# A change to a kernel

A Trainium2 kernel in Tile for eight cores. Each change is traced through the code before it is run; then its result is given, and at the end why.

## The inputs

From the reference program:

~~~python
kernel_name = 'mk_xattn_ffn_d1_seqx_r8_16c7c4'
~~~

The reference program's inputs, by name, type and shape, before any split over the cores:

~~~text
x: bfloat16 [4, 256, 256]
ctx_1024: bfloat16 [4, 256, 128]
L0_xattn_in_proj_w: bfloat16 [256, 128]
L0_xattn_conv_w: bfloat16 [256, 1, 4]
L0_xattn_conv_b: bfloat16 [256]
L0_xattn_x_proj_w: bfloat16 [40, 256]
L0_xattn_dt_proj_w: bfloat16 [256, 8]
L0_xattn_dt_proj_b: bfloat16 [256]
L0_xattn_A_log: bfloat16 [256, 16]
L0_xattn_D: bfloat16 [256]
L0_ffn_gate_w: bfloat16 [256, 16]
L0_ffn_expert_bias: bfloat16 [16]
L0_ffn_shared_gate_w: bfloat16 [256, 128]
L0_ffn_shared_up_w: bfloat16 [256, 128]
L0_ffn_shared_down_w: bfloat16 [128, 256]
L0_ffn_experts_gate_up: bfloat16 [16, 256, 256]
L0_ffn_experts_down: bfloat16 [16, 128, 256]
~~~

## The kernel

This version passes the check below.

~~~python
from concourse import bass, mybir
from concourse.libnrt import get_dma_mask_from_physical, PhysicalAddress, logical_to_physical_core_id
BF = mybir.dt.bfloat16
F32 = mybir.dt.float32
AF = mybir.ActivationFunctionType
OP = mybir.AluOpType
EN = mybir.EngineType
def input_shard_spec():
    b = ("core_a", "core_b")
    return {
        "x": (b, "hbm", None),
        "ctx_1024": (b, None, None),
        "L0_xattn_dt_proj_w": ("hbm", None),
        "L0_xattn_dt_proj_b": ("hbm",),
        "L0_xattn_A_log": ("hbm", None),
        "L0_xattn_D": ("hbm",),
    }
def _phys(rank_on_chip, arm):
    first = arm.logical - arm.logical % 8
    return logical_to_physical_core_id(first + rank_on_chip, arm.node_id_4 & 1, trn_type="TRN2")
def kernel(tc, ins, outs):
    nc = tc.nc
    out = outs[0]
    V, S, T, G = nc.vector, nc.scalar, nc.tensor, nc.gpsimd
    w = {k[3:]: v for k, v in ins.items() if k.startswith("L0_")}
    order = {EN.PE, EN.Activation, EN.DVE, EN.Pool, EN.SP}
    with (
        tc.sbuf_pool(name="sb", bufs=1) as P,
        tc.sbuf_pool(name="rot", bufs=3) as R,
        tc.psum_pool(name="psb", bufs=6) as PB,
        tc.psum_pool(name="psa", bufs=1) as PA,
        tc.manual_schedule(engines=order),
    ):
        def bank(shape, dtype=F32):
            return PB.tile(shape, dtype, name="bank", tag="b")
        idt = P.tile([128, 128], BF, name="idt")
        G.memset(idt[:], 1.0)
        G.affine_select(out=idt[:], in_=idt[:], compare_op=OP.is_equal, fill=0.0, base=0,
                        pattern=[[-1, 128]], channel_multiplier=1)
        X = P.tile([128, 2, 128], BF, name="X")
        GA = P.tile([128, 3, 256], BF, name="GA")
        GB = P.tile([128, 4, 256], BF, name="GB")
        junk = P.tile([128, 512], BF, name="junk")
        V.memset(junk[:], 0.0)
        V.memset(GA[:].bitcast(mybir.dt.uint32), 0)
        V.memset(GB[:].bitcast(mybir.dt.uint32), 0)
        xin = P.tile([128, 2, 260], BF, name="xin")
        V.memset(xin[:, :, 0:3], 0.0)
        dA = P.tile([128, 3, 2, 256], F32, name="dA")
        V.memset(dA[:, :, :, 0:1], 0.0)
        def dummy(n, width=512):
            t = bank([128, 512])
            for _ in range(n):
                T.matmul(t[:, 0:width], lhsT=junk[:, 0:128], rhs=junk[:, 0:width], start=True, stop=True)
        cw = P.tile([128, 2, 4], BF, name="cw")
        inp = P.tile([128, 2, 128], BF, name="inp")
        ctx = P.tile([128, 2, 128], BF, name="ctx")
        xp = P.tile([40, 256], BF, name="xp")
        x = P.tile([128, 256], BF, name="x")
        dtw = P.tile([128, 8], BF, name="dtw")
        cb = P.tile([128, 2], BF, name="cb")
        dtb = P.tile([128, 1], BF, name="dtb")
        alog = P.tile([16, 128], BF, name="alog")
        dsk = P.tile([128, 1], BF, name="dsk")
        gw = P.tile([128, 2, 16], BF, name="gw")
        eb = P.tile([128, 16], BF, name="eb")
        wgu = P.tile([128, 17, 2, 256], BF, name="wgu")
        wdn = P.tile([128, 17, 256], BF, name="wdn")
        nc.sync.dma_start(ctx[:], ins["ctx_1024"].rearrange("o (c p) m -> p (o c) m", p=128))
        S.dma_start(inp[:], w["xattn_in_proj_w"].rearrange("(c p) m -> p c m", p=128))
        S.preload_act_table_set("silu_and_others")
        nc.sync.dma_start(cw[:], w["xattn_conv_w"].rearrange("(c p) o k -> p c (o k)", p=128))
        nc.sync.dma_start(xp[:], w["xattn_x_proj_w"][:, :])
        nc.sync.dma_start(dtw[:], w["xattn_dt_proj_w"][:, :])
        nc.sync.dma_start(cb[:], w["xattn_conv_b"].rearrange("(c p) -> p c", p=128), allow_slow_non_contiguous=True)
        nc.sync.dma_start(x[:], ins["x"].rearrange("o p d -> p (o d)"))
        nc.sync.dma_start(dtb[:], w["xattn_dt_proj_b"].rearrange("(p o) -> p o", o=1))
        nc.sync.dma_start(alog[:], w["xattn_A_log"].rearrange("(g e) n -> g (e n)", e=8))
        nc.sync.dma_start(dsk[:], w["xattn_D"].rearrange("(p o) -> p o", o=1))
        nc.sync.dma_start(gw[:], w["ffn_gate_w"].rearrange("(c p) e -> p c e", p=128))
        nc.sync.dma_start(eb[:], w["ffn_expert_bias"][:].partition_broadcast(128))
        nc.sync.dma_start(wgu[:, 16, :, 0:128], w["ffn_shared_gate_w"].rearrange("(c p) j -> p c j", p=128))
        nc.sync.dma_start(wgu[:, 16, :, 128:256], w["ffn_shared_up_w"].rearrange("(c p) j -> p c j", p=128))
        for e in range(0, 16, 4):
            nc.sync.dma_start(wgu[:, e:e + 4], w["ffn_experts_gate_up"][e:e + 4].rearrange("e (c p) j -> p e c j", p=128))
        nc.sync.dma_start(wdn[:, 16], w["ffn_shared_down_w"][:, :])
        for e in range(0, 16, 8):
            nc.sync.dma_start(wdn[:, e:e + 8], w["ffn_experts_down"][e:e + 8].rearrange("e p d -> p e d"))
        with tc.collective(replica_groups=[list(range(8))], shared_outs=[X[:], GA[:], GB[:]], sems=3) as cc:
            s_x, s_a, s_b = cc.sems
            mh = P.tile([128, 1], F32, name="mh")
            G.memset(mh[:], -0.5)
            pid = V.partition_id()
            h = pid % 2
            dg = P.tile([128, 2, 4, 128], BF, name="dg")
            G.tensor_tensor(dg[:, 1], idt[:].unsqueeze(1).to_broadcast([128, 4, 128]),
                            cw[:, 1].unsqueeze(2).to_broadcast([128, 4, 128]), OP.mult)
            rep = P.tile([128, 16 * 8, 16], BF, name="rep")
            G.tensor_copy(rep[:], idt[:].unsqueeze(2).to_broadcast([128, 128, 16]))
            repf = rep[:].rearrange("p (g e) n -> p g (e n)", g=16)
            red = P.tile([128, 248], BF, name="red")
            G.memset(red[:], 1.0)
            G.affine_select(out=red[:], in_=red[:], compare_op=OP.is_ge, fill=0.0, base=16 * 120,
                            pattern=[[-16, 248]], channel_multiplier=1)
            G.affine_select(out=red[:], in_=red[:], compare_op=OP.is_ge, fill=0.0, base=-16 * 120 + 15,
                            pattern=[[16, 248]], channel_multiplier=-1)
            dD = P.tile([128, 128], BF, name="dD")
            G.tensor_tensor(dD[:], idt[:], dsk[:].to_broadcast([128, 128]), OP.mult)
            dummy(4)
            dummy(1, 128)
            psc = bank([128, 256], BF)
            for j in range(2):
                T.transpose(psc[:, j * 128:(j + 1) * 128], ctx[:, j], idt[:])
            dummy(1, 256)
            psi = bank([128, 256], BF)
            for j in range(2):
                T.transpose(psi[:, j * 128:(j + 1) * 128], inp[:, j], idt[:])
            cT = P.tile([128, 256], BF, name="cT")
            V.tensor_copy(cT[:], psc[:])
            iT = P.tile([128, 256], BF, name="iT")
            S.copy(iT[:], psi[:])
            cwf = P.tile([128, 4], F32, name="cwf")
            V.tensor_copy(cwf[:], cw[:, 0])
            for k in range(2):
                V.tensor_scalar(dg[:, 0, k], idt[:], cwf[:, k:k + 1], None, OP.mult)
            dummy(1)
            dummy(1, 128)
            pxi = []
            for c in range(2):
                pxi.append(bank([128, 256]))
                T.matmul(pxi[c][:], lhsT=iT[:, c * 128:(c + 1) * 128], rhs=cT[:], start=True, stop=True)
            S.copy(xin[:, 0, 3:259], pxi[0][:])
            for k in range(2, 4):
                V.tensor_scalar(dg[:, 0, k], idt[:], cwf[:, k:k + 1], None, OP.mult)
            V.tensor_copy(xin[:, 1, 3:259], pxi[1][:])
            psd = bank([8, 128], BF)
            T.transpose(psd[:], dtw[:], idt[:])
            dtT = P.tile([8, 128], BF, name="dtT")
            S.copy(dtT[:], psd[:])
            psv = []
            for c in range(2):
                psv.append(bank([128, 256]))
                for k in range(4):
                    T.matmul(psv[c][:], lhsT=dg[:, c, k], rhs=xin[:, c, k:k + 256], start=(k == 0), stop=(k == 3))
            st = P.tile([128, 6], F32, name="st")
            V.bn_stats(st[:], x[:])
            mv = P.tile([128, 2], F32, name="mv")
            V.bn_aggr(mv[:], st[:])
            zr = P.tile([128, 5], F32, name="zr")
            G.tensor_scalar(zr[:, 0:1], mv[:, 1:2], 1e-5, None, OP.add)
            G.tensor_tensor(zr[:, 1:2], zr[:, 0:1], mh[:], OP.pow)
            G.tensor_tensor(zr[:, 2:3], zr[:, 1:2], mv[:, 0:1], OP.mult)
            G.tensor_scalar(zr[:, 3:5], zr[:, 1:3], -1.0, None, OP.mult)
            u = P.tile([128, 2, 256], BF, name="u")
            for c in range(2):
                S.activation(u[:, c], psv[c][:], AF.Silu, bias=cb[:, c:c + 1])
            S.preload_act_table_set("natural_log_exp_and_others")
            pxd = bank([128, 2, 128])
            for j in range(2):
                T.matmul(pxd[:, j], lhsT=xp[0:8, j * 128:(j + 1) * 128], rhs=dtT[:], start=True, stop=True)
            pst = bank([128, 2, 48], BF)
            for j in range(2):
                T.transpose(pst[:, j, 0:40], xp[:, j * 128:(j + 1) * 128], idt[0:40, 0:40])
            psl = bank([128, 16], BF)
            T.transpose(psl[:], alog[:], idt[0:16, 0:16])
            xdt = P.tile([128, 2, 128], BF, name="xdt")
            V.tensor_copy(xdt[:], pxd[:])
            xBC = P.tile([128, 2, 2, 8, 16], BF, name="xBC")
            for c in range(2):
                V.tensor_copy(xBC[:, c, 0], pst[:, c, 8:24].unsqueeze(1).to_broadcast([128, 8, 16]))
            psdt = bank([128, 256])
            for c in range(2):
                T.matmul(psdt[:], lhsT=xdt[:, c], rhs=u[:, c], start=(c == 0), stop=(c == 1))
            psBC = [bank([128, 256]) for _ in range(2)]
            def mmBC(i):
                for c in range(2):
                    T.matmul(psBC[i][:], lhsT=xBC[:, c, i].rearrange("p e n -> p (e n)"), rhs=u[:, c],
                             start=(c == 0), stop=(c == 1))
            mmBC(0)
            psx = PA.tile([128, 2, 128], BF, name="psx", tag="res")
            for c in range(2):
                T.transpose(psx[:, c], x[:, c * 128:(c + 1) * 128], idt[:])
            mn = P.tile([128, 256], F32, name="mn")
            V.tensor_scalar(mn[:], psdt[:], dtb[:], 40.0, OP.add, OP.min)
            al = P.tile([128, 16], F32, name="al")
            V.tensor_copy(al[:], psl[:])
            vb = P.tile([128, 256], BF, name="vb")
            V.tensor_scalar(vb[:], psdt[:], dtb[:], None, OP.add)
            for c in range(2):
                V.tensor_copy(xBC[:, c, 1], pst[:, c, 24:40].unsqueeze(1).to_broadcast([128, 8, 16]))
            mmBC(1)
            uo = u[:, bass.ds(h, 1)].rearrange("p o l -> p (o l)")
            uown = P.tile([128, 256], BF, name="uown")
            V.tensor_copy(uown[:], uo)
            BC = P.tile([128, 2, 256], BF, name="BC")
            S.activation(mn[:], mn[:], AF.Exp)
            ea = P.tile([128, 16], F32, name="ea")
            S.activation(ea[:], al[:], AF.Exp)
            lnb = P.tile([128, 256], BF, name="lnb")
            S.activation(lnb[:], mn[:], AF.Ln, bias=1.0)
            dd = P.tile([128, 2, 256], BF, name="dd")
            V.tensor_tensor(dd[:, 0], vb[:], lnb[:], OP.max)
            nA = P.tile([128, 16], F32, name="nA")
            V.tensor_scalar(nA[:], ea[:], -1.0, None, OP.mult)
            V.tensor_tensor(dd[:, 1], dd[:, 0], uown[:], OP.mult)
            V.tensor_copy(BC[:, 0], psBC[0][:])
            Md = P.tile([128, 2, 128], BF, name="Md")
            G.memset(Md[:, 1], -1.0 / 256.0)
            G.tensor_scalar(Md[:, 0], idt[:], -1.0 / 256.0, None, OP.add)
            onb = P.tile([128, 128], BF, name="onb")
            G.memset(onb[:], 1.0)
            gwh = P.tile([128, 2, 16], BF, name="gwh")
            G.tensor_scalar(gwh[:], gw[:], -0.5, None, OP.mult)
            ebf = P.tile([128, 16], F32, name="ebf")
            G.tensor_scalar(ebf[:], eb[:], 2.0, None, OP.mult)
            zt = P.tile([128, 256], F32, name="zt")
            G.tensor_scalar(zt[:], x[:], zr[:, 1:2], zr[:, 2:3], OP.mult, OP.subtract)
            py = PA.tile([128, 256], F32, name="py", tag="acc")
            prs, scs, bus, sts = {}, {}, {}, {}
            def both(i):
                return BC[:, i].unsqueeze(1).to_broadcast([128, 2, 256])
            def do_rep(q):
                prs[q] = [bank([128, 2, 256]) for _ in range(2)]
                for i in range(2):
                    for j in range(2):
                        T.matmul(prs[q][i][:, j], lhsT=repf[:, 2 * q + j], rhs=dd[:, i], start=True, stop=True)
            def do_dur(q):
                dur = R.tile([128, 2, 256], BF, name="dur")
                S.copy(dur[:], prs[q][1][:])
                bus[q] = R.tile([128, 2, 256], BF, name="bu", bufs=4)
                G.tensor_tensor(bus[q][:], dur[:], both(0), OP.mult)
            def do_exp(q, js=(0, 1)):
                for j in js:
                    S.activation(dA[:, q % 3, j, 1:256], prs[q][0][:, j, 1:256], AF.Exp,
                                 scale=nA[:, 2 * q + j:2 * q + j + 1])
            def do_scan(q):
                sts[q] = R.tile([128, 2, 256], BF, name="st_")
                V.tensor_tensor_scan(sts[q][:].rearrange("p j l -> p (j l)"),
                                     dA[:, q % 3].rearrange("p j l -> p (j l)"),
                                     bus[q][:].rearrange("p j l -> p (j l)"), 0.0, OP.mult, OP.add)
            on_pool = (5,)
            def do_c(q):
                scs[q] = R.tile([128, 2, 256], BF, name="sc_")
                (G if q in on_pool else V).tensor_tensor(scs[q][:], sts[q][:], both(1), OP.mult)
            def do_red(q):
                for j in range(2):
                    g = 2 * q + j
                    T.matmul(py[:], lhsT=red[:, 120 - 8 * g:248 - 8 * g], rhs=scs[q][:, j], start=False,
                             stop=(q == 7 and j == 1))
            do_rep(0)
            do_rep(1)
            bus[0] = R.tile([128, 2, 256], BF, name="bu", bufs=4)
            sts[0] = R.tile([128, 2, 256], BF, name="st_")
            scs[0] = R.tile([128, 2, 256], BF, name="sc_")
            do_exp(0, (0,))
            for j in range(2):
                V.tensor_tensor(bus[0][:, j], prs[0][1][:, j], BC[:, 0], OP.mult)
            T.matmul(py[:], lhsT=dD[:], rhs=uown[:], start=True, stop=False)
            do_dur(1)
            do_exp(0, (1,))
            do_exp(1)
            do_rep(2)
            do_dur(2)
            V.tensor_tensor_scan(sts[0][:, 0], dA[:, 0, 0], bus[0][:, 0], 0.0, OP.mult, OP.add)
            V.tensor_copy(BC[:, 1], psBC[1][:])
            V.tensor_tensor_scan(sts[0][:, 1], dA[:, 0, 1], bus[0][:, 1], 0.0, OP.mult, OP.add)
            for j in range(2):
                V.tensor_tensor(scs[0][:, j], sts[0][:, j], BC[:, 1], OP.mult)
            do_rep(3)
            xT = P.tile([128, 2, 128], BF, name="xT")
            cm = P.tile([128, 16], F32, name="cm")
            ze = P.tile([128, 256], F32, name="ze")
            sz = P.tile([128, 256], F32, name="sz")
            late = None
            for q in range(1, 8):
                if q + 1 < 8:
                    do_exp(q + 1)
                if q + 2 < 8:
                    do_dur(q + 2)
                if q == 3:
                    S.copy(xT[:], psx[:])
                if q == 7:
                    S.activation(ze[:], x[:], AF.Exp, scale=zr[:, 3:4], bias=zr[:, 2:3])
                    S.activation(ze[:], ze[:], AF.Ln, bias=1.0)
                    S.activation(ze[:], ze[:], AF.Exp, scale=-1.0)
                    S.preload_act_table_set("silu_and_others")
                if q + 3 < 8:
                    do_rep(q + 3)
                if q > 4:
                    dummy(2)
                do_scan(q)
                if q - 1 in on_pool:
                    do_c(q - 1)
                    late = q - 1
                    continue
                if q > 1:
                    do_c(q - 1)
                if late is not None:
                    do_red(late)
                    late = None
                do_red(q - 1)
            G.tensor_tensor(sz[:], zt[:], ze[:], OP.mult)
            do_c(7)
            if late is not None:
                do_red(late)
            do_red(7)
            snd = P.tile([128, 128], BF, name="snd")
            oth = bass.ds((1 - h) * 128, 128)
            own = bass.ds(h * 128, 128)
            V.tensor_tensor(snd[:], py[:, oth], sz[:, oth], OP.mult)
            V.tensor_tensor(X[:, bass.ds(h, 1)].rearrange("p o l -> p (o l)"), py[:, own], sz[:, own], OP.mult)
            for arm in tc.SwitchCoreId([EN.Pool], n=512):
                me = arm.pa
                hh = me.phys & 1
                to = PhysicalAddress.from_phys(me.phys ^ 1)
                cc.remote_dma(X[:, hh], snd[:], remote_sem=s_x, pid=to.pnc, routing_id=to.rid,
                              dma_engine_mask=get_dma_mask_from_physical(me.phys, to.phys))
            px = [bank([128, 128]) for _ in range(2)]
            for c in range(2):
                for k in range(2):
                    T.matmul(px[c][:], lhsT=Md[:, c ^ k], rhs=xT[:, k], start=(k == 0), stop=False)
            pl = bank([128, 16])
            for k in range(2):
                T.matmul(pl[:], lhsT=xT[:, k], rhs=gwh[:, k], start=(k == 0), stop=False)
            x1 = PA.tile([128, 256], F32, name="x1", tag="res")
            T.matmul(x1[:], lhsT=idt[:], rhs=x[:], start=True, stop=False)
            pcm = bank([128, 16])
            for c in range(2):
                T.matmul(pcm[:], lhsT=onb[:], rhs=gwh[:, c], start=(c == 0), stop=(c == 1))
            S.copy(cm[:], pcm[:])
            dummy(3)
            cc.wait_inc(s_x, 16, acquire=[X[:]])
            for c in range(2):
                for k in range(2):
                    T.matmul(px[c][:], lhsT=Md[:, c ^ k], rhs=X[:, k], start=False, stop=(k == 1))
            for c in range(2):
                T.matmul(x1[:, c * 128:(c + 1) * 128], lhsT=X[:, c], rhs=idt[:], start=False, stop=(c == 1))
            for k in range(2):
                T.matmul(pl[:], lhsT=X[:, k], rhs=gwh[:, k], start=False, stop=(k == 1))
            xb = P.tile([128, 2, 128], BF, name="xb")
            V.tensor_copy(xb[:, 0], px[0][:])
            S.copy(xb[:, 1], px[1][:])
            st2 = P.tile([128, 6], F32, name="st2")
            V.bn_stats(st2[:], x1[:])
            mv2 = P.tile([128, 2], F32, name="mv2")
            V.bn_aggr(mv2[:], st2[:])
            r = P.tile([128, 2], F32, name="r")
            G.tensor_scalar(r[:, 0:1], mv2[:, 1:2], 1e-5, None, OP.add)
            G.tensor_tensor(r[:, 1:2], r[:, 0:1], mh[:], OP.pow)
            rr = r[:, 1:2]
            nl = P.tile([128, 16], F32, name="nl")
            V.scalar_tensor_tensor(nl[:], cm[:], mv2[:, 0:1], pl[:], OP.mult, OP.subtract)
            sg = P.tile([128, 16], F32, name="sg")
            S.activation(sg[:], nl[:], AF.Tanh, scale=rr)
            sel = P.tile([128, 16], F32, name="sel")
            m8 = P.tile([128, 8], F32, name="m8")
            cbu = P.tile([128, 16], F32, name="cbu")
            cs = P.tile([128, 1], F32, name="cs")
            cr = P.tile([128, 16], F32, name="cr")
            dgc = P.tile([128, 17, 128], BF, name="dgc")
            po = PA.tile([128, 256], F32, name="po", tag="acc")
            xs = P.tile([128, 256], F32, name="xs")
            units = [[e, e + 1] for e in range(0, 14, 2)] + [[14, 15], [16]]
            NU = len(units)
            pgs, sls, hss, hts = {}, {}, {}, {}
            def do_gu(i):
                es = units[i]
                n = len(es)
                pgs[i] = bank([128, 2, 256])
                for c in range(2):
                    T.matmul(pgs[i][:, 0:n], lhsT=xb[:, c], rhs=wgu[:, es[0]:es[0] + n, c],
                             start=(c == 0), stop=(c == 1))
            def do_silu(i):
                n = len(units[i])
                sls[i] = R.tile([128, 2, 128], BF, name="sl", bufs=5)
                S.activation(sls[i][:, 0:n], pgs[i][:, 0:n, 0:128], AF.Silu, scale=rr)
            def do_mul(i):
                n = len(units[i])
                hss[i] = R.tile([128, 2, 128], BF, name="hs", bufs=5)
                V.tensor_tensor(hss[i][:, 0:n], pgs[i][:, 0:n, 128:256], sls[i][:, 0:n], OP.mult)
            def do_tr(i):
                n = len(units[i])
                pt = bank([128, 2, 128])
                for k, e in enumerate(units[i]):
                    T.matmul(pt[:, k], lhsT=hss[i][:, k], rhs=dgc[:, e], start=True, stop=True)
                hts[i] = R.tile([128, 2, 128], BF, name="ht")
                if i == NU - 1:
                    V.tensor_copy(hts[i][:, 0:n], pt[:, 0:n])
                else:
                    S.copy(hts[i][:, 0:n], pt[:, 0:n])
            def do_down(i):
                for k, e in enumerate(units[i]):
                    T.matmul(po[:], lhsT=hts[i][:, k], rhs=wdn[:, e], start=(e == 0), stop=(e == 16))
            ahead = 5
            for i in range(ahead):
                do_gu(i)
                do_silu(i)
            V.tensor_tensor(sel[:], sg[:], ebf[:], OP.add)
            V.tensor_scalar(sg[:], sg[:], 0.5, 0.5, OP.mult, OP.add)
            V.max(m8[:], sel[:])
            V.scalar_tensor_tensor(cbu[:], sel[:], m8[:, 1:2], sg[:], OP.is_ge, OP.mult, accum_out=cs[:])
            do_mul(0)
            for e in range(6, 16, 2):
                G.tensor_tensor(dgc[:, e:e + 2], idt[:].unsqueeze(1).to_broadcast([128, 2, 128]),
                                cbu[:, e:e + 2].unsqueeze(2).to_broadcast([128, 2, 128]), OP.mult)
            for i in range(3):
                for e in units[i]:
                    V.tensor_scalar(dgc[:, e], idt[:], cbu[:, e:e + 1], None, OP.mult)
                do_mul(i + 1)
            V.tensor_scalar(cs[:], cs[:], 1e-20, None, OP.add)
            do_mul(4)
            V.tensor_scalar(dgc[:, 16], idt[:], cs[:], None, OP.mult)
            V.reciprocal(cr[:, 0:1], cs[:])
            V.tensor_tensor(cr[:, 1:2], cr[:, 0:1], rr, OP.mult)
            for i in range(NU + 2):
                if i < NU:
                    do_tr(i)
                if i == 0:
                    S.copy(xs[:], x1[:])
                if i + ahead < NU:
                    do_gu(i + ahead)
                    do_silu(i + ahead)
                    do_mul(i + ahead)
                if i >= 2:
                    do_down(i - 2)
            ob = P.tile([128, 256], BF, name="ob")
            V.scalar_tensor_tensor(ob[:], po[:], cr[:, 1:2], xs[:], OP.mult, OP.add)
            outv = out.rearrange("b (h p) d -> p (b h) d", p=128)
            for arm in tc.SwitchCoreId([EN.Pool], n=512):
                me, r_ = arm.pa, arm.logical % 8
                zero = _phys(0, arm)
                if r_:
                    to = PhysicalAddress.from_phys(zero)
                    cc.remote_dma(GA[:, r_ - 1] if r_ < 4 else GB[:, r_ - 4], ob[:],
                                  remote_sem=s_a if r_ < 4 else s_b, pid=to.pnc, routing_id=to.rid,
                                  dma_engine_mask=get_dma_mask_from_physical(me.phys, to.phys))
                else:
                    for rk, sem, buf in ((range(1, 4), s_a, GA), (range(4, 8), s_b, GB)):
                        total = sum(bin(get_dma_mask_from_physical(_phys(k, arm), me.phys)).count("1") for k in rk)
                        cc.wait_inc(sem, total, acquire=[buf[:]])
            S.dma_start(outv[:, 0], ob[:])
            S.dma_start(outv[:, 1:4], GA[:])
            nc.sync.dma_start(outv[:, 4:8], GB[:])
~~~

## The check

Each version is built for the chip and then run in the instruction-level simulator with its race detector on. The run must end, and the outputs must be finite and agree with the reference within bounds. A version can fail by a data race, a semaphore race, a deadlock, NaN or inf, wrong values, a read of memory that it has not written, or a refusal by the build. The simulator fills memory that was never written with NaN and refuses most reads of bytes that still belong to an earlier tile. Tile gives a tile its slot at its first write; tiles of one tag take their slots in the order in which the code first writes them, while other ready work may be reordered; a deadlock over slots is found when the kernel is built.

## Change 1, to the kernel above

~~~diff
--- before.py
+++ after.py
@@ -66,8 +66,8 @@
         eb = P.tile([128, 16], BF, name="eb")
         wgu = P.tile([128, 17, 2, 256], BF, name="wgu")
         wdn = P.tile([128, 17, 256], BF, name="wdn")
-        nc.sync.dma_start(ctx[:], ins["ctx_1024"].rearrange("o (c p) m -> p (o c) m", p=128))
-        S.dma_start(inp[:], w["xattn_in_proj_w"].rearrange("(c p) m -> p c m", p=128))
+        nc.sync.dma_start(ctx[:], ins["ctx_1024"].rearrange("o (p c) m -> p (o c) m", p=128))
+        S.dma_start(inp[:], w["xattn_in_proj_w"].rearrange("(p c) m -> p c m", p=128))
         S.preload_act_table_set("silu_and_others")
         nc.sync.dma_start(cw[:], w["xattn_conv_w"].rearrange("(c p) o k -> p c (o k)", p=128))
         nc.sync.dma_start(xp[:], w["xattn_x_proj_w"][:, :])
@@ -107,18 +107,18 @@
             dD = P.tile([128, 128], BF, name="dD")
             G.tensor_tensor(dD[:], idt[:], dsk[:].to_broadcast([128, 128]), OP.mult)
             dummy(4)
+            psc = bank([128, 256], BF)
+            for j in range(2):
+                T.transpose(psc[:, j * 128:(j + 1) * 128], ctx[:, j], idt[:])
             dummy(1, 128)
-            psc = bank([128, 256], BF)
-            for j in range(2):
-                T.transpose(psc[:, j * 128:(j + 1) * 128], ctx[:, j], idt[:])
-            dummy(1, 256)
             psi = bank([128, 256], BF)
             for j in range(2):
                 T.transpose(psi[:, j * 128:(j + 1) * 128], inp[:, j], idt[:])
             cT = P.tile([128, 256], BF, name="cT")
             V.tensor_copy(cT[:], psc[:])
             iT = P.tile([128, 256], BF, name="iT")
-            S.copy(iT[:], psi[:])
+            S.copy(iT[:].rearrange("m (p c) -> m p c", c=2), psi[:].rearrange("m (c p) -> m p c", c=2))
+            cTv = cT[:].rearrange("m (c p) -> m p c", c=2)
             cwf = P.tile([128, 4], F32, name="cwf")
             V.tensor_copy(cwf[:], cw[:, 0])
             for k in range(2):
@@ -128,7 +128,7 @@
             pxi = []
             for c in range(2):
                 pxi.append(bank([128, 256]))
-                T.matmul(pxi[c][:], lhsT=iT[:, c * 128:(c + 1) * 128], rhs=cT[:], start=True, stop=True)
+                T.matmul(pxi[c][:], lhsT=iT[:, c * 128:(c + 1) * 128], rhs=cTv, start=True, stop=True)
             S.copy(xin[:, 0, 3:259], pxi[0][:])
             for k in range(2, 4):
                 V.tensor_scalar(dg[:, 0, k], idt[:], cwf[:, k:k + 1], None, OP.mult)
@@ -203,7 +203,8 @@
             nA = P.tile([128, 16], F32, name="nA")
             V.tensor_scalar(nA[:], ea[:], -1.0, None, OP.mult)
             V.tensor_tensor(dd[:, 1], dd[:, 0], uown[:], OP.mult)
-            V.tensor_copy(BC[:, 0], psBC[0][:])
+            for i in range(2):
+                S.copy(BC[:, i], psBC[i][:])
             Md = P.tile([128, 2, 128], BF, name="Md")
             G.memset(Md[:, 1], -1.0 / 256.0)
             G.tensor_scalar(Md[:, 0], idt[:], -1.0 / 256.0, None, OP.add)
@@ -213,8 +214,6 @@
             G.tensor_scalar(gwh[:], gw[:], -0.5, None, OP.mult)
             ebf = P.tile([128, 16], F32, name="ebf")
             G.tensor_scalar(ebf[:], eb[:], 2.0, None, OP.mult)
-            zt = P.tile([128, 256], F32, name="zt")
-            G.tensor_scalar(zt[:], x[:], zr[:, 1:2], zr[:, 2:3], OP.mult, OP.subtract)
             py = PA.tile([128, 256], F32, name="py", tag="acc")
             prs, scs, bus, sts = {}, {}, {}, {}
             def both(i):
@@ -252,23 +251,22 @@
             bus[0] = R.tile([128, 2, 256], BF, name="bu", bufs=4)
             sts[0] = R.tile([128, 2, 256], BF, name="st_")
             scs[0] = R.tile([128, 2, 256], BF, name="sc_")
-            do_exp(0, (0,))
+            do_exp(0)
             for j in range(2):
                 V.tensor_tensor(bus[0][:, j], prs[0][1][:, j], BC[:, 0], OP.mult)
             T.matmul(py[:], lhsT=dD[:], rhs=uown[:], start=True, stop=False)
             do_dur(1)
-            do_exp(0, (1,))
             do_exp(1)
             do_rep(2)
             do_dur(2)
             V.tensor_tensor_scan(sts[0][:, 0], dA[:, 0, 0], bus[0][:, 0], 0.0, OP.mult, OP.add)
-            V.tensor_copy(BC[:, 1], psBC[1][:])
             V.tensor_tensor_scan(sts[0][:, 1], dA[:, 0, 1], bus[0][:, 1], 0.0, OP.mult, OP.add)
             for j in range(2):
                 V.tensor_tensor(scs[0][:, j], sts[0][:, j], BC[:, 1], OP.mult)
             do_rep(3)
             xT = P.tile([128, 2, 128], BF, name="xT")
             cm = P.tile([128, 16], F32, name="cm")
+            zt = P.tile([128, 256], F32, name="zt")
             ze = P.tile([128, 256], F32, name="ze")
             sz = P.tile([128, 256], F32, name="sz")
             late = None
@@ -280,6 +278,7 @@
                 if q == 3:
                     S.copy(xT[:], psx[:])
                 if q == 7:
+                    S.activation(zt[:], x[:], AF.Identity, scale=zr[:, 1:2], bias=zr[:, 4:5])
                     S.activation(ze[:], x[:], AF.Exp, scale=zr[:, 3:4], bias=zr[:, 2:3])
                     S.activation(ze[:], ze[:], AF.Ln, bias=1.0)
                     S.activation(ze[:], ze[:], AF.Exp, scale=-1.0)
~~~

### Trace

1. The diff in order, without judgement.
   - Load hunk: `ctx` and `inp` change from `(c p)` to `(p c)` row grouping; the tiles [128, 2, 128] keep their shapes.
   - Transpose hunk: `dummy(1, 128)` now follows `psc`; `dummy(1, 256)` goes, so tag "b" has one tile fewer. The `iT` copy becomes a permuted 3-D copy on ScalarE, and `cTv` is a new view of `cT`.
   - Matmul hunk: `rhs=cT[:]` becomes `rhs=cTv`, shape [128, 128, 2], into `pxi[c]`, shape [128, 256].
   - BC hunk: both halves of `BC` are written by `S.copy` before the scan section; two VectorE copies go.
   - `zt`: the GpSimd `tensor_scalar` goes. An `AF.Identity` activation at q == 7 replaces it, and the tile is declared later.
   - `do_exp(0, (0,))` and `do_exp(0, (1,))` become one `do_exp(0)` ahead of `do_dur(1)`.

2. Does the new `ctx` load keep the row order? `"o (p c) m -> p (o c) m"` gives ctx[p, c, m] = row 2p+c. The transposes give psc[m, c*128+p] = row 2p+c, column m, and `cT` copies that flat. `cTv` is `cT[:].rearrange("m (c p) -> m p c", c=2)`, so cTv[m, p, c] is row 2p+c. Flattened position l = 2p+c therefore holds row l. First trip: l=0 reads column 0. l=1 reads column 128, which is p=0, c=1, row 1. Middle: l=129 is p=64, c=1, column 192, row 129. Last: l=255 is p=127, c=1, column 255, row 255. The sequence order entering `xin[:, c, 3:259]` is the natural one, as before.

3. Can `(o c)` be merged now that the c stride is 128 elements while the o stride is 256*128? The extent of o is 1, since `ctx` has two middle entries and p=128, so its stride is never walked. An unchanged line has the same form: `ins["x"].rearrange("o p d -> p (o d)")` merges an extent-1 o of stride 128*256 with a d of extent 256, so its strides do not chain either. The grouping is legal. Each partition now reads 2 rows of 128 bf16, one 512-byte run, and the last dim stays contiguous.

4. Does `inp` still give channels in order? psi[m, c*128+p] = weight row 2p+c. The copy writes `iT[:].rearrange("m (p c) -> m p c", c=2)` from `psi[:].rearrange("m (c p) -> m p c", c=2)`, both [128, 128, 2]. So iT[m, 2p+c] = weight row 2p+c. `iT[:, 0:128]` is channels 0 to 127 and `iT[:, 128:256]` channels 128 to 255, matching `cw` and `cb`, which still use `(c p)`. The read is bf16 from PSUM, at 2-byte aligned addresses with inner step 128. The Trainium skill (PSUM page) allows ScalarE to read PSUM in any dtype at a multiple of its element size, and the write is to SBUF, so the 4-byte write rule is not involved.

5. Is the matmul with a strided moving operand legal? Output is 256 fp32 in one bank; the moving side has 128*2 = 256 elements, inner step 128 elements, under a 16-bit step, all within the partition's own row of 256. Partitions come from dim 0 alone. The PSUM cacheline penalty concerns PSUM patterns, and this stride is in SBUF, so only speed is in question. Output is 2-D and operand 3-D with equal counts. Whether the builder insists on equal rank is not shown by a printed line; the Trainium skill does not say. This remains a small residual risk of refusal.

6. Does the one-tile shift in tag "b" make a slot cycle? First writes are now: 1 dummy(4), 2 psc, 3 dummy, 4 psi, 5 and 6 dummies, 7 and 8 pxi, 9 psd, 10 and 11 psv, 12 pxd, 13 pst, 14 psl, 15 psdt, 16 and 17 psBC, 18 and 19 prs[0], 20 and 21 prs[1], 22 and 23 prs[2].
   - With six slots, a later tile needs a slot that an earlier one has released: psc is released after `V.tensor_copy(cT...)` has read it, psi after `S.copy(iT...)`, pxi[0] after `S.copy(xin[:, 0, 3:259]...)`, psv[1] after its Silu.
   - pst's last readers are the VectorE `xBC[:, c, 1]` copies. These come before `mmBC(1)`.
   - psl is read by `al`, psdt by `mn` and `vb`; 22 and 23 wait on the `S.copy(BC...)` pair. 24 and 25 wait on prs[0], read by `do_exp(0)` and the `bus[0]` products.
   
   Every release precedes its successor in the written order. The dummies have no reader and release at their own matmuls. The question closes with no cycle.

7. Can the moved BC copies stall ScalarE? ScalarE runs Exp(mn), Exp(al), Ln, BC[0], BC[1], then `do_exp(0)`. BC[1] needs `mmBC(1)`, which needs `xBC[:, c, 1]` and `u`; VectorE writes xBC after `mn`, `al` and `vb`, none of which waits on a later ScalarE result. TensorE issues `mmBC(1)` before `do_rep(0)`. The `dd` products wait on `lnb`, ahead of the copies on ScalarE. All edges point forward.

8. Are all readers of `BC` after its writes? `bus[0]` reads BC[:, 0] on VectorE, `do_dur` reads `both(0)` on GpSimd, and `scs[0]` and `do_c` read BC[:, 1] (q=5 on GpSimd). Both writes now stand before every one of them in the code, so Tile orders them across engines. The removed `V.tensor_copy(BC[:, 1]...)` leaves no orphan read: the loop `for i in range(2)` supplies that half.

9. Does merging `do_exp(0)` change a value? It writes `dA[:, 0, 0, 1:256]` and `dA[:, 0, 1, 1:256]` from `prs[0][0]`; column 0 is the earlier VectorE zero. The scans read both halves later. `do_dur(1)` reads `prs[1][1]`, a different bank written by `do_rep(1)`. Only the ScalarE order differs.

10. Is the new `zt` the same quantity? The old one was x*zr1 - zr2. `zr[:, 3:5]` is the negative of `zr[:, 1:3]`, so zr4 = -zr2, and Identity computes x*zr1 + zr4, equal to it. All five `zr` columns are written by GpSimd well before. `zt`, an fp32 tile of one slot, is declared before the loop, written at q == 7 and read by `G.tensor_tensor(sz[:], zt[:], ze[:], OP.mult)` after it. The Trainium skill's ScalarE page says cheap functions such as identity are in every set, so the exp/ln set active there contains it. The next `silu` preload follows the three `ze` activations.

11. Does anything in the exchange move? No semaphore, remote transfer or acquire line is altered, and `snd` and `X` take `py` and `sz` as before. SBUF tiles keep their sizes. The PSUM "res" and "acc" tags are untouched.

12. Weighing. The riskiest new access is the permuted pair, `cTv` as moving operand and the interleaving copy into `iT`. It closes by index: both put row 2p+c at position 2p+c. The slot chain and ScalarE order close without a cycle, and `zt` is algebraically unchanged. What is left is the rank difference of `rhs=cTv` against `pxi[c][:]`, with equal element counts, as a small chance of refusal. The forecast is that the version passes.

Verdict before the run: it passes the check (chance of passing: 90 in 100).

### Result

The version passed the check.

## Why change 1 passed

A near version was refused by the build:

~~~text
AssertionError: matmul: the stationary operand (lhsT) lowers to [[256, 128], [1, 64], [128, 2]], which must be a [K, M] pattern with exactly one free dimension (got 3 dims including the partition dim); slice or rearrange lhsT so its free dims merge (the compiler back end: "RHS AP can only have one free dimension")
~~~

From that version to this one:

~~~diff
--- before.py
+++ after.py
@@ -118,7 +118,6 @@
             V.tensor_copy(cT[:], psc[:])
             iT = P.tile([128, 256], BF, name="iT")
-            S.copy(iT[:], psi[:])
+            S.copy(iT[:].rearrange("m (p c) -> m p c", c=2), psi[:].rearrange("m (c p) -> m p c", c=2))
             cTv = cT[:].rearrange("m (c p) -> m p c", c=2)
-            iTv = iT[:].rearrange("m (c p) -> m p c", c=2)
             cwf = P.tile([128, 4], F32, name="cwf")
             V.tensor_copy(cwf[:], cw[:, 0])
@@ -130,5 +129,5 @@
             for c in range(2):
                 pxi.append(bank([128, 256]))
-                T.matmul(pxi[c][:], lhsT=iTv[:, c * 64:(c + 1) * 64], rhs=cTv, start=True, stop=True)
+                T.matmul(pxi[c][:], lhsT=iT[:, c * 128:(c + 1) * 128], rhs=cTv, start=True, stop=True)
             S.copy(xin[:, 0, 3:259], pxi[0][:])
             for k in range(2, 4):
~~~

The change loads `ctx` and `inp` with row 2p+c on partition p, so each transpose leaves columns in c-major order and something must restore the order; here that is done at or before the matmul into `pxi`. It could most easily have broken at the weight side, the stationary operand.

The line that keeps it right is `S.copy(iT[:].rearrange("m (p c) -> m p c", c=2), psi[:].rearrange("m (c p) -> m p c", c=2))`. It moves column c*128+p to 2p+c while evacuating PSUM, so `iT[:, c * 128:(c + 1) * 128]` is a contiguous 128-column slice with one free dimension.

The near version left `iT` in c-major order and passed `iTv[:, c * 64:(c + 1) * 64]` as lhsT. That view lowers to `[[256, 128], [1, 64], [128, 2]]`: two free dimensions, steps 1 and 128, that cannot merge. The build refused it. The deciding rule comes from the message: lhsT must be a [K, M] pattern with exactly one free dimension.

The moving operand `cTv` has the same kind of two-step pattern and stands unchanged in both versions; the passing run shows the builder accepts it as rhs. Its order is right because position 2p+c reads column c*128+p, row 2p+c.

On a chip. No chip run of this version is shown, and a pass in the simulator leaves that open.

The trace in hindsight. The forecast was right. Steps 2 and 4 decided it, by showing that both operands carry row 2p+c at position 2p+c; step 4 also names the contiguous `iT` slices, though without the one-free-dimension rule for lhsT. Step 5 left open whether rhs and output must have equal rank; the pass settles that this rhs is accepted. Recounting the tag "b" order in step 6 gives the same numbers.

In step 10, "All five `zr` columns are written by GpSimd well before" holds: four GpSimd instructions write columns 0, 1, 2 and 3 to 4, five columns in all.

To carry over. When a load is regrouped from `(c p)` to `(p c)` and the order is repaired by views at a matmul, check that the lhsT view still merges to one free dimension; a permuting copy at PSUM evacuation achieves that, while the rhs here may keep two.
